# A change to a kernel

A Trainium2 kernel in Tile for eight cores. Each change is traced through the code before it is run; then its result is given, and at the end why.

## The inputs

From the reference program:

~~~python
kernel_name = 'mk_perceiver_d1_seqx_r4_83832b'
~~~

The reference program's inputs, by name, type and shape, before any split over the cores:

~~~text
x: bfloat16 [1, 256, 256]
ctx_1024: bfloat16 [1, 4096, 256]
L0_xattn_Wq: bfloat16 [256, 256]
L0_xattn_bq: bfloat16 [256]
L0_xattn_Wk: bfloat16 [256, 256]
L0_xattn_bk: bfloat16 [256]
L0_xattn_Wv: bfloat16 [256, 256]
L0_xattn_bv: bfloat16 [256]
L0_attn_w_qkv: bfloat16 [256, 768]
L0_attn_ln_w: bfloat16 [256]
L0_attn_w_proj: bfloat16 [256, 256]
L0_ffn_ln_g: bfloat16 [256]
L0_ffn_ln_b: bfloat16 [256]
L0_ffn_attn_w: bfloat16 [256, 256]
L0_ffn_attn_b: bfloat16 [256]
L0_ffn_gate_w: bfloat16 [256, 8]
L0_ffn_w1: bfloat16 [8, 256, 1024]
L0_ffn_b1: bfloat16 [8, 1024]
L0_ffn_w2: bfloat16 [8, 1024, 256]
L0_ffn_b2: bfloat16 [8, 256]
L0_ffn_next_w: bfloat16 [256, 256]
L0_ffn_next_b: bfloat16 [256]
~~~

## The kernel

This version passes the check below. Lines that stand in the diff are not repeated here, as marked.

~~~python
import numpy as np
import ml_dtypes
import concourse.bass as bass
from concourse import mybir
BF = mybir.dt.bfloat16
F32 = mybir.dt.float32
ACT = mybir.ActivationFunctionType
# ... lines 8 to 54 stand in the diff
    tab_np, msk_np, off = _tables()
    tab_d = nc.inline_tensor(tab_np, name="ktab")
    msk_d = nc.inline_tensor(msk_np, name="kmsk")
    GROUPS = [list(range(8))]
    with tc.sbuf_pool(name="sb", bufs=1) as sb, tc.psum_pool(name="ps", bufs=8) as ps:
        def T(shape, dt, name):
# ... lines 61 to 158 stand in the diff
            for dc in range(2):
                nc.tensor.matmul(pb[:, cc : cc + 1], wT[:, 1, dc, cc * 128 : cc * 128 + 128], colsb[:, dc : dc + 1], start=dc == 0, stop=dc == 1)
        nc.vector.tensor_scalar(bm[:], pb[:], 1.0 / 16, None, ALU.mult)
# ... lines 162 to 184 stand in the diff
            for ac in range(2):
# ... lines 186 to 350 stand in the diff
        pc = PS([1, 256])
        for a in range(2):
# ... lines 353 to 410 stand in the diff
~~~

## The check

Each version is built for the chip and then run in the instruction-level simulator with its race detector on. The run must end, and the outputs must be finite and agree with the reference within bounds. A version can fail by a data race, a semaphore race, a deadlock, NaN or inf, wrong values, a read of memory that it has not written, or a refusal by the build. The simulator fills memory that was never written with NaN and refuses most reads of bytes that still belong to an earlier tile. Tile gives a tile its slot at its first write; tiles of one tag take their slots in the order in which the code first writes them, while other ready work may be reordered; a deadlock over slots is found when the kernel is built.

## Change 1, to the kernel above

~~~diff
--- before.py
+++ after.py
@@ -8,47 +8,41 @@
 ALU = mybir.AluOpType
 AX = mybir.AxisListType
 def input_shard_spec():
+    eight = ("core_a", "core_b", "hbm")
     return {
-        "ctx_1024": (None, ("core_a", "core_b", "hbm"), None),
-        "L0_ffn_w1": (("core_b", "hbm"), None, None),
-        "L0_ffn_b1": (("core_b", "hbm"), None),
-        "L0_ffn_w2": (("core_b", "hbm"), None, None),
-        "L0_ffn_b2": (("core_b", "hbm"), None),
+        "ctx_1024": (None, eight, None),
+        "L0_ffn_w1": (eight, None, None),
+        "L0_ffn_b1": (eight, None),
+        "L0_ffn_w2": (eight, None, None),
+        "L0_ffn_b2": (eight, None),
     }
 def _tables():
     p = np.arange(128)
     parts = {}
-    parts["ident"] = np.eye(128)
-    comb = np.zeros((128, 98))
-    comb[p, 33 + 2 * (p % 16)] = 1.0
-    parts["comb"] = comb
+    parts["comb"] = np.concatenate(
+        [p[:, None] % 16 == np.arange(32)[None, :], p[:, None] % 16 + 16 == np.arange(32)[None, :]], axis=1
+    ) * 1.0
     parts["hmask"] = (p[:, None] // 16 == np.arange(8)[None, :]) * 0.25
-    parts["bmask"] = (p[:, None] // 32 == np.arange(64)[None, :] // 16) * 1.0
-    parts["perm"] = (p[:, None] == (p[None, :] ^ 16)) * 1.0
-    parts["seli"] = (p[:, None] % 32 == np.arange(32)[None, :]) * 1.0
+    parts["bmask"] = (p[:, None] // 16 == p[None, :] // 16) * 1.0
+    parts["seli"] = (p[:, None] % 16 == np.arange(16)[None, :]) * 1.0
+    parts["nmask"] = (p[:, None] // 16 % 2 == np.arange(2)[None, :]) * 1.0
     b1s = np.zeros((128, 256))
-    for k in range(16):
-        b1s[k, k * 16 : k * 16 + 16] = 1.0
+    for k in range(8):
+        b1s[k, k * 32 : k * 32 + 32] = 1.0
     parts["b1s"] = b1s
-    b2s = np.zeros((128, 32))
-    for k in range(2):
-        b2s[k, k * 16 : k * 16 + 16] = 1.0
-    parts["b2s"] = b2s
     off, cols, o = {}, [], 0
     for k, v in parts.items():
         off[k] = (o, o + v.shape[1])
         cols.append(v)
         o += v.shape[1]
     tab = np.concatenate(cols, axis=1)
-    if tab.shape[1] % 2:
-        tab = np.pad(tab, ((0, 0), (0, 1)))
-    msk = np.zeros((2, 128, 64))
-    i = p % 32
-    l = np.arange(32)
-    for par in range(2):
-        msk[par, :, :32] = np.where(l[None, :] <= i[:, None], 0.0, -1e30)
-        msk[par, :, 32:] = 0.0 if par == 1 else -1e30
-    return tab.astype(ml_dtypes.bfloat16), msk.astype(ml_dtypes.bfloat16), off
+    msk = np.zeros((4, 128, 4, 2, 16))
+    i = p % 16
+    for q in range(4):
+        for r4 in range(4):
+            ok = 16 * r4 + np.arange(16)[None, :] <= 16 * q + i[:, None]
+            msk[q, :, r4, :, :] = np.where(ok, 0.0, -1e30)[:, None, :]
+    return tab.astype(ml_dtypes.bfloat16), msk.reshape(4, 128, 128).astype(ml_dtypes.bfloat16), off
 def kernel(tc, ins, outs):
     nc = tc.nc
     out = outs[0]
@@ -61,98 +55,112 @@
             return sb.tile(shape, dt, name=name)
         def PS(shape, dt=F32, name="pt"):
             return ps.tile(shape, dt, name=name, tag="ps")
+        def wload(eng, t, name):
+            eng.dma_start(out=t, in_=ins[name].rearrange("(k p) c -> p k c", p=128))
+        nc.scalar.preload_act_table_set("natural_log_exp_and_others")
+        wqk = T([128, 2, 2, 256], BF, "wqk")
         x_sb = T([128, 2, 256], BF, "x_sb")
-        nc.sync.dma_start(out=x_sb[:], in_=ins["x"].rearrange("o (p n) c -> (o p) n c", n=2))
-        tab = T([128, tab_np.shape[1]], BF, "tab")
-        wqk = T([128, 2, 2, 256], BF, "wqk")
-        nc.scalar.dma_start(out=wqk[:, 0], in_=ins["L0_xattn_Wq"].rearrange("(k p) c -> p k c", p=128))
-        nc.scalar.dma_start(out=wqk[:, 1], in_=ins["L0_xattn_Wk"].rearrange("(k p) c -> p k c", p=128))
-        nc.sync.dma_start(out=tab[:], in_=tab_d[:, :])
+        xf = ins["x"].rearrange("o s c -> (o s) c")
+        nc.sync.dma_start(out=x_sb[:], in_=xf.rearrange("(n p) c -> p n c", n=2))
+        wload(nc.scalar, wqk[:, 0], "L0_xattn_Wq")
+        wload(nc.sync, wqk[:, 1], "L0_xattn_Wk")
         ctx = T([128, 4, 256], BF, "ctx")
-        nc.sync.dma_start(out=ctx[:], in_=ins["ctx_1024"].rearrange("o (p n) c -> (o p) n c", n=4))
-        wv = T([128, 2, 256], BF, "wv")
-        nc.sync.dma_start(out=wv[:], in_=ins["L0_xattn_Wv"].rearrange("(k p) c -> p k c", p=128))
+        nc.scalar.dma_start(out=ctx[:], in_=ins["ctx_1024"].rearrange("o (p n) c -> (o p) n c", n=4))
+        warm = T([128, 512], BF, "warm")
+        nc.vector.memset(warm[:], 0.0)
+        ones = T([128, 128], BF, "ones")
+        nc.vector.memset(ones[:], 1.0)
+        eps5 = T([128, 1], F32, "eps5")
+        nc.vector.memset(eps5[:], 1e-5)
+        eps6 = T([128, 1], F32, "eps6")
+        nc.vector.memset(eps6[:], 1e-6)
+        eps10 = T([128, 1], F32, "eps10")
+        nc.vector.memset(eps10[:], 1e-10)
+        v = T([128, 4, 257], BF, "v")
+        nc.vector.memset(v[:, :, 256:257], 1.0)
+        identt = T([128, 128], BF, "identt")
+        nc.gpsimd.affine_select(out=identt[:], in_=ones[:], pattern=[[-1, 128]], compare_op=ALU.is_equal, fill=0.0, base=0, channel_multiplier=1)
+        ident = identt[:]
         rows = T([8, 128], BF, "rows")
         for k, nm in enumerate(["L0_xattn_bq", "L0_attn_ln_w", "L0_ffn_ln_g", "L0_ffn_ln_b"]):
             nc.gpsimd.dma_start(out=rows[2 * k : 2 * k + 2, :], in_=ins[nm].rearrange("(a p) -> a p", p=128))
+        wv = T([128, 2, 256], BF, "wv")
+        wload(nc.sync, wv[:], "L0_xattn_Wv")
+        tab = T([128, tab_np.shape[1]], BF, "tab")
+        nc.sync.dma_start(out=tab[:], in_=tab_d[:, :])
         wqkv = T([128, 2, 768], BF, "wqkv")
-        nc.sync.dma_start(out=wqkv[:], in_=ins["L0_attn_w_qkv"].rearrange("(k p) c -> p k c", p=128))
+        wload(nc.sync, wqkv[:], "L0_attn_w_qkv")
+        bvb = T([32, 256], BF, "bvb")
+        nc.gpsimd.dma_start(out=bvb[:], in_=ins["L0_xattn_bv"][:].partition_broadcast(32))
+        pid = nc.sync.partition_id()
+        xg = T([32, 256], BF, "xg")
+        nc.sync.dma_start(out=xg[:].rearrange("(n r) c -> n r c", n=2), in_=xf.rearrange("(n p) c -> n p c", n=2)[:, bass.ds(pid * 16, 16), :])
+        mask = T([128, 128], BF, "mask")
+        nc.sync.dma_start(out=mask[:], in_=msk_d[bass.ds(pid % 4, 1), :, :].rearrange("o p c -> (o p) c"))
         aw = T([128, 2, 256], BF, "aw")
-        nc.sync.dma_start(out=aw[:], in_=ins["L0_ffn_attn_w"].rearrange("(k p) c -> p k c", p=128))
-        bvb = T([64, 256], BF, "bvb")
-        nc.gpsimd.dma_start(out=bvb[:], in_=ins["L0_xattn_bv"][:].partition_broadcast(64))
-        pid = nc.sync.partition_id()
-        xg = T([64, 256], BF, "xg")
-        xf = ins["x"].rearrange("o s c -> (o s) c")
-        nc.sync.dma_start(out=xg[0:32, :], in_=xf[bass.ds(pid * 32, 32), :])
-        sib = pid // 2 * 64 + (1 - pid % 2) * 32
-        nc.sync.dma_start(out=xg[32:64, :], in_=xf[bass.ds(sib, 32), :])
-        mask = T([128, 64], BF, "mask")
-        nc.sync.dma_start(out=mask[:], in_=msk_d[bass.ds(pid % 2, 1), :, :].rearrange("o p c -> (o p) c"))
+        wload(nc.sync, aw[:], "L0_ffn_attn_w")
         wp = T([128, 2, 256], BF, "wp")
-        nc.sync.dma_start(out=wp[:], in_=ins["L0_attn_w_proj"].rearrange("(k p) c -> p k c", p=128))
+        wload(nc.sync, wp[:], "L0_attn_w_proj")
         abr = T([1, 256], BF, "abr")
-        nc.sync.dma_start(out=abr[:], in_=ins["L0_ffn_attn_b"].rearrange("(o c) -> o c", o=1))
-        b1r = T([16, 128], BF, "b1r")
-        nc.sync.dma_start(out=b1r[:], in_=ins["L0_ffn_b1"].rearrange("e (f p) -> (e f) p", p=128))
-        b2r = T([2, 256], BF, "b2r")
-        nc.sync.dma_start(out=b2r[:], in_=ins["L0_ffn_b2"][:, :])
+        nc.gpsimd.dma_start(out=abr[:], in_=ins["L0_ffn_attn_b"].rearrange("(o c) -> o c", o=1))
+        b1r = T([8, 128], BF, "b1r")
+        nc.gpsimd.dma_start(out=b1r[:], in_=ins["L0_ffn_b1"].rearrange("e (f p) -> (e f) p", p=128))
+        b2r = T([1, 256], BF, "b2r")
+        nc.gpsimd.dma_start(out=b2r[:], in_=ins["L0_ffn_b2"][:, :])
         nbr = T([1, 256], BF, "nbr")
-        nc.sync.dma_start(out=nbr[:], in_=ins["L0_ffn_next_b"].rearrange("(o c) -> o c", o=1))
-        w1 = T([128, 2, 2, 1024], BF, "w1")
-        w2 = T([128, 2, 8, 256], BF, "w2")
-        for e in range(2):
-            nc.sync.dma_start(out=w1[:, e], in_=ins["L0_ffn_w1"][e].rearrange("(k p) c -> p k c", p=128))
-        for e in range(2):
-            nc.sync.dma_start(out=w2[:, e], in_=ins["L0_ffn_w2"][e].rearrange("(k p) c -> p k c", p=128))
+        nc.gpsimd.dma_start(out=nbr[:], in_=ins["L0_ffn_next_b"].rearrange("(o c) -> o c", o=1))
+        w1 = T([128, 2, 1024], BF, "w1")
+        nc.sync.dma_start(out=w1[:], in_=ins["L0_ffn_w1"].rearrange("e (k p) c -> p (e k) c", p=128))
+        w2 = T([128, 8, 256], BF, "w2")
         nw = T([128, 2, 256], BF, "nw")
-        nc.sync.dma_start(out=nw[:], in_=ins["L0_ffn_next_w"].rearrange("(k p) c -> p k c", p=128))
         def c_(name, rows_=128):
             a, b = off[name]
             return tab[:rows_, a:b]
-        ident = c_("ident")
-        eps5 = T([128, 1], F32, "eps5")
-        nc.gpsimd.memset(eps5[:], 1e-5)
-        eps6 = T([128, 1], F32, "eps6")
-        nc.gpsimd.memset(eps6[:], 1e-6)
-        eps10 = T([128, 1], F32, "eps10")
-        nc.gpsimd.memset(eps10[:], 1e-10)
-        ones = T([128, 128], BF, "ones")
-        nc.gpsimd.memset(ones[:], 1.0)
-        vbd = T([128, 4, 64], BF, "vbd")
-        nc.gpsimd.memset(vbd[:], 0.0)
+        pw = PS([128, 512])
+        for _ in range(5):
+            nc.tensor.matmul(pw[:], warm[:, 0:128], warm[:], start=True, stop=True)
         def rsqrt(dst, src, eps_t, scale=1.0, n=128):
             nc.scalar.activation(dst, src, ACT.Ln, bias=eps_t[:n, :], scale=scale)
             nc.scalar.activation(dst, dst, ACT.Exp, scale=-0.5)
-        xn = T([128, 2, 256], BF, "xn")
+        xc = T([128, 2, 256], BF, "xc")
         st = T([128, 2, 6], F32, "st")
         mv = T([128, 2, 2], F32, "mv")
-        rs = T([128, 2, 1], F32, "rs")
+        rs = T([128, 2], F32, "rs")
+        dg = T([128, 2, 128], BF, "dg")
         for n in range(2):
             nc.vector.bn_stats(st[:, n], x_sb[:, n])
+        for n in range(2):
             nc.vector.bn_aggr(mv[:, n], st[:, n])
-        rsqrt(rs[:, :, 0], mv[:, :, 1], eps5)
-        for n in range(2):
-            nc.vector.tensor_scalar(xn[:, n], x_sb[:, n], mv[:, n, 0:1], rs[:, n], ALU.subtract, ALU.mult)
+        rsqrt(rs[:], mv[:, :, 1], eps5)
+        for n in range(2):
+            nc.vector.tensor_scalar(xc[:, n], x_sb[:, n], mv[:, n, 0:1], None, ALU.subtract)
+        for n in range(2):
+            nc.vector.tensor_scalar(dg[:, n], ident, rs[:, n : n + 1], None, ALU.mult)
         wT = T([128, 2, 2, 256], BF, "wT")
         for w in range(2):
             pt = PS([128, 2, 256], BF)
             for dc in range(2):
                 for ac in range(2):
                     nc.tensor.transpose(pt[:, dc, ac * 128 : ac * 128 + 128], wqk[:, w, ac, dc * 128 : dc * 128 + 128], ident)
-            (nc.scalar.copy if w == 0 else nc.vector.tensor_copy)(wT[:, w], pt[:])
-        cols = T([128, 8], F32, "cols")
-        colsb = T([128, 8], BF, "colsb")
-        pt = PS([128, 8], BF)
-        nc.tensor.transpose(pt[:], rows[:], ident[:8, :8])
-        nc.vector.tensor_copy(colsb[:], pt[:])
-        nc.vector.tensor_copy(cols[:], pt[:])
+            nc.scalar.copy(wT[:, w], pt[:])
         m_sb = T([128, 2, 256], BF, "m_sb")
         pm = PS([128, 2, 256])
         for ac in range(2):
             for dc in range(2):
                 nc.tensor.matmul(pm[:, ac], wT[:, 0, dc, ac * 128 : ac * 128 + 128], wT[:, 1, dc], start=dc == 0, stop=dc == 1)
         nc.scalar.mul(m_sb[:], pm[:], 1.0 / 16)
+        xT = T([128, 2, 2, 128], BF, "xT")
+        pt = PS([128, 2, 2, 128])
+        for n in range(2):
+            for ac in range(2):
+                nc.tensor.matmul(pt[:, ac, n], xc[:, n, ac * 128 : ac * 128 + 128], dg[:, n], start=True, stop=True)
+        nc.vector.tensor_copy(xT[:], pt[:])
+        cols = T([128, 8], F32, "cols")
+        colsb = T([128, 8], BF, "colsb")
+        ptc = PS([128, 8], BF)
+        nc.tensor.transpose(ptc[:], rows[:], ident[:8, :8])
+        nc.vector.tensor_copy(colsb[:], ptc[:])
+        nc.vector.tensor_copy(cols[:], ptc[:])
         bm = T([128, 2], F32, "bm")
         pb = PS([128, 2])
         for cc in range(2):
@@ -162,23 +170,9 @@
         ctxT = T([128, 2, 4, 128], BF, "ctxT")
         for cc in range(2):
             pt = PS([128, 4, 128], BF)
-            for n in range(4):
-                nc.tensor.transpose(pt[:, n], ctx[:, n, cc * 128 : cc * 128 + 128], ident)
+            for k in range(4):
+                nc.tensor.transpose(pt[:, k], ctx[:, k, cc * 128 : cc * 128 + 128], ident)
             (nc.scalar.copy if cc == 0 else nc.vector.tensor_copy)(ctxT[:, cc], pt[:])
-        v = T([128, 4, 256], BF, "v")
-        for h in range(2):
-            pv = PS([128, 2, 256])
-            for k in range(2):
-                n = 2 * h + k
-                for cc in range(2):
-                    nc.tensor.matmul(pv[:, k], ctxT[:, cc, n], wv[:, cc], start=cc == 0, stop=cc == 1)
-            nc.scalar.copy(v[:, 2 * h : 2 * h + 2], pv[:])
-        xT = T([128, 2, 2, 128], BF, "xT")
-        pt = PS([128, 2, 2, 128], BF)
-        for n in range(2):
-            for ac in range(2):
-                nc.tensor.transpose(pt[:, ac, n], xn[:, n, ac * 128 : ac * 128 + 128], ident)
-        nc.vector.tensor_copy(xT[:], pt[:])
         qk = T([128, 2, 2, 128], BF, "qk")
         pq = PS([128, 2, 256])
         for cc in range(2):
@@ -186,165 +180,186 @@
                 nc.tensor.matmul(pq[:, cc], m_sb[:, ac, cc * 128 : cc * 128 + 128], xT[:, ac], start=ac == 0, stop=ac == 1)
         nc.vector.tensor_scalar(qk[:, 0], pq[:, 0], bm[:, 0:1], None, ALU.add)
         nc.scalar.activation(qk[:, 1], pq[:, 1], ACT.Identity, bias=bm[:, 1:2])
-        nmax = T([128, 2], F32, "nmax")
-        lsum = T([128, 2], F32, "lsum")
-        pexp = T([128, 2, 512], BF, "pexp")
-        pT = T([128, 2, 4, 128], BF, "pT")
+        nmb = T([128, 2], BF, "nmb")
+        sts = []
         for n in range(2):
             s = PS([128, 512])
             for cc in range(2):
                 nc.tensor.matmul(s[:], qk[:, cc, n], ctxT[:, cc], start=cc == 0, stop=cc == 1)
-            nc.vector.tensor_reduce(nmax[:, n : n + 1], s[:], AX.X, ALU.max, negate=True)
-            nc.scalar.activation(pexp[:, n], s[:], ACT.Exp, bias=nmax[:, n : n + 1], accum_out=lsum[:, n : n + 1])
-        nmall = T([128, 8, 2], F32, "nmall")
+            nc.vector.tensor_reduce(nmb[:, n : n + 1], s[:], AX.X, ALU.max, negate=True)
+        for n in range(2):
+            sT = PS([128, 4, 128])
+            sts.append(sT)
+            for k in range(4):
+                for cc in range(2):
+                    nc.tensor.matmul(sT[:, k], ctxT[:, cc, k], qk[:, cc, n], start=k == 0 and cc == 0, stop=False, skip_group_check=True)
+        for h in range(2):
+            pv = PS([128, 2, 256])
+            for k in range(2):
+                for cc in range(2):
+                    nc.tensor.matmul(pv[:, k], ctxT[:, cc, 2 * h + k], wv[:, cc], start=cc == 0, stop=cc == 1)
+            nc.scalar.copy(v[:, 2 * h : 2 * h + 2, 0:256], pv[:])
+        pT = T([128, 2, 4, 128], BF, "pT")
+        for n in range(2):
+            nc.tensor.matmul(sts[n][:], nmb[:, n : n + 1].to_broadcast([128, 128]), ident.unsqueeze(1).to_broadcast([128, 4, 128]), start=False, stop=True, skip_group_check=True)
+            nc.scalar.activation(pT[:, n], sts[n][:], ACT.Exp)
+        nmall = T([128, 8, 2], BF, "nmall")
         with tc.collective(replica_groups=GROUPS, shared_outs=[nmall[:]], sems=1) as cc_:
             (recv,) = cc_.sems
-            inc = cc_.remote_dma_broadcast_einops(nmall[:], nmax[:], remote_sem=recv, repeat="R p f -> S p R f")
+            inc = cc_.remote_dma_broadcast_einops(nmall[:], nmb[:], remote_sem=recv, repeat="R p f -> S p R f")
             cc_.wait_inc(recv, inc, acquire=[nmall[:]])
         ngm = T([128, 2], F32, "ngm")
         nc.vector.tensor_reduce(ngm[:], nmall[:].rearrange("p r n -> p n r"), AX.X, ALU.min)
-        wdf = T([128, 2], F32, "wdf")
-        nc.vector.tensor_sub(wdf[:], ngm[:], nmax[:])
-        stat = T([128, 4], BF, "stat")
-        nc.scalar.activation(stat[:, 0:2], wdf[:], ACT.Exp)
-        wgt = T([128, 4], F32, "wgt")
-        nc.vector.tensor_copy(wgt[:, 0:2], stat[:, 0:2])
-        nc.vector.tensor_mul(stat[:, 2:4], lsum[:], wgt[:, 0:2])
-        psw = PS([128, 4])
-        nc.tensor.matmul(psw[:], c_("perm"), stat[:], start=True, stop=True)
-        pTs = T([128, 2, 4, 128], BF, "pTs")
-        for n in range(2):
-            pt = PS([128, 4, 128], BF)
+        wgt = T([128, 2], F32, "wgt")
+        nc.vector.tensor_sub(wgt[:], ngm[:], nmb[:])
+        nc.scalar.activation(wgt[:], wgt[:], ACT.Exp)
+        obuf = T([128, 2, 258], BF, "obuf")
+        nc.gpsimd.memset(obuf[:, :, 257:258], 0.0)
+        for n in range(2):
+            po = PS([128, 257])
             for k in range(4):
-                nc.tensor.transpose(pt[:, k], pexp[:, n, k * 128 : k * 128 + 128], ident)
-            (nc.scalar.copy if n == 0 else nc.vector.tensor_copy)(pT[:, n], pt[:])
-            sw = pt[:].rearrange("p k (a s r) -> p (k a) s r", s=2, r=16)[:, :, ::-1]
-            (nc.scalar.copy if n == 0 else nc.vector.tensor_copy)(pTs[:, n].rearrange("p k (a s r) -> p (k a) s r", s=2, r=16), sw)
-        obuf = T([128, 4, 258], BF, "obuf")
-        nc.gpsimd.memset(obuf[:, :, 257:258], 0.0)
-        nc.vector.tensor_copy(obuf[:, 0:2, 256], stat[:, 2:4])
-        nc.vector.tensor_copy(wgt[:, 2:4], psw[:, 0:2])
-        nc.vector.tensor_copy(obuf[:, 2:4, 256], psw[:, 2:4])
-        for ab in range(2):
-            po = PS([128, 2, 256])
-            for n in range(2):
-                for k in range(4):
-                    lhs = (pT, pTs)[ab][:, n, k]
-                    nc.tensor.matmul(po[:, n], lhs, v[:, k], start=k == 0, stop=k == 3)
-            j = 2 * ab
-            nc.vector.tensor_scalar(obuf[:, j, 0:256], po[:, 0], wgt[:, j : j + 1], None, ALU.mult)
-            nc.scalar.mul(obuf[:, j + 1, 0:256], po[:, 1], wgt[:, j + 1 : j + 2])
-        rbuf = T([128, 4, 258], BF, "rbuf")
+                nc.tensor.matmul(po[:], pT[:, n, k], v[:, k], start=k == 0, stop=k == 3)
+            if n == 0:
+                nc.vector.tensor_scalar(obuf[:, n, 0:257], po[:], wgt[:, n : n + 1], None, ALU.mult)
+            else:
+                nc.scalar.mul(obuf[:, n, 0:257], po[:], wgt[:, n : n + 1])
+        rbuf = T([128, 2, 258], BF, "rbuf")
         with tc.collective(replica_groups=GROUPS, shared_outs=[rbuf[:]], sems=1) as cc_:
             (recv,) = cc_.sems
             inc = cc_.remote_dma_broadcast_einops(rbuf[:], obuf[:], remote_sem=recv, rearrange="R (S r) b f -> S (R r) b f")
             cc_.wait_inc(recv, inc, acquire=[rbuf[:]])
-        px = PS([64, 257])
+        nc.gpsimd.tensor_copy(w2[0:1, 0, 0:1], rbuf[0:1, 0, 0:1])
+        nc.sync.dma_start(out=w2[:], in_=ins["L0_ffn_w2"].rearrange("e (k p) c -> p (e k) c", p=128))
+        wload(nc.sync, nw[:], "L0_ffn_next_w")
+        px = PS([32, 257])
         ca, _ = off["comb"]
-        for j in range(4):
-            o = 33 - (j // 2 * 32 + j % 2)
-            nc.tensor.matmul(px[:], tab[:, ca + o : ca + o + 64], rbuf[:, j, 0:257], start=j == 0, stop=j == 3)
+        for n in range(2):
+            nc.tensor.matmul(px[:], tab[:, ca + 32 * n : ca + 32 * n + 32], rbuf[:, n, 0:257], start=n == 0, stop=n == 1)
         nc.gpsimd.tensor_add(xg[:], xg[:], bvb[:])
-        rl = T([64, 1], F32, "rl")
+        rl = T([32, 1], F32, "rl")
         nc.vector.reciprocal(rl[:], px[:, 256:257])
-        x1 = T([64, 256], F32, "x1")
+        x1 = T([32, 256], F32, "x1")
         nc.vector.scalar_tensor_tensor(x1[:], px[:, 0:256], rl[:], xg[:], ALU.mult, ALU.add)
-        def stats(src, n, name):
-            s6 = T([n, 6], F32, name + "s6")
-            m2 = T([n, 2], F32, name + "m2")
+        def stats(src, name):
+            s6 = T([32, 6], F32, name + "s6")
+            m2 = T([32, 2], F32, name + "m2")
             nc.vector.bn_stats(s6[:], src)
             nc.vector.bn_aggr(m2[:], s6[:])
             return m2
-        m2 = stats(x1[:], 64, "a")
-        r1 = T([64, 1], F32, "r1")
-        rsqrt(r1[:], m2[:, 1:2], eps5, n=64)
-        x1n = T([64, 256], BF, "x1n")
-        nc.vector.tensor_scalar(x1n[:], x1[:], m2[:, 0:1], r1[:], ALU.subtract, ALU.mult)
+        m2 = stats(x1[:], "a")
+        r1 = T([32, 1], F32, "r1")
+        rsqrt(r1[:], m2[:, 1:2], eps5, n=32)
+        x1c = T([32, 256], BF, "x1c")
+        nc.vector.tensor_scalar(x1c[:], x1[:], m2[:, 0:1], None, ALU.subtract)
+        d1 = T([32, 32], BF, "d1")
+        nc.vector.tensor_scalar(d1[:], ident[:32, :32], r1[:], None, ALU.mult)
         x1b = T([32, 256], BF, "x1b")
-        nc.gpsimd.tensor_copy(x1b[:], x1[0:32, :])
-        pt = PS([128, 2, 64], BF)
+        nc.gpsimd.tensor_copy(x1b[:], x1[:])
+        pt = PS([128, 2, 32])
         for ac in range(2):
-            nc.tensor.transpose(pt[:, ac], x1n[:, ac * 128 : ac * 128 + 128], ident[:64, :64])
-        x1T = T([128, 2, 2, 64], BF, "x1T")
-        nc.vector.tensor_copy(x1T[:, :, 0], pt[:])
-        nc.scalar.copy(x1T[:, :, 1], pt[:])
-        pqk = PS([128, 2, 96])
+            nc.tensor.matmul(pt[:, ac], x1c[:, ac * 128 : ac * 128 + 128], d1[:], start=True, stop=True)
+        x1T = T([128, 2, 32], BF, "x1T")
+        nc.vector.tensor_copy(x1T[:], pt[:])
+        x1Ta = T([128, 2, 8, 32], BF, "x1Ta")
+        with tc.collective(replica_groups=GROUPS, shared_outs=[x1Ta[:]], sems=1) as cc_:
+            (recv,) = cc_.sems
+            inc = cc_.remote_dma_broadcast_einops(x1Ta[:], x1T[:], remote_sem=recv, repeat="R p a t -> S p a R t")
+            cc_.wait_inc(recv, inc, acquire=[x1Ta[:]])
+        pqk = PS([128, 2, 64])
+        for w in (1, 0):
+            for dc in range(2):
+                for ac in range(2):
+                    nc.tensor.matmul(pqk[:, dc, w * 32 : w * 32 + 32], wqkv[:, ac, w * 256 + dc * 128 : w * 256 + dc * 128 + 128], x1T[:, ac], start=ac == 0, stop=ac == 1)
+        sq = T([128, 2, 64], BF, "sq")
+        nc.scalar.activation(sq[:], pqk[:], ACT.Square)
+        pss = PS([128, 64])
+        for dc in range(2):
+            nc.tensor.matmul(pss[:], ones[:], sq[:, dc], start=dc == 0, stop=dc == 1)
+        lss = T([128, 64], F32, "lss")
+        rqk = T([128, 64], BF, "rqk")
+        nc.scalar.activation(lss[:], pss[:], ACT.Ln, bias=eps6[:], scale=1.0 / 256)
+        nc.scalar.activation(rqk[:], lss[:], ACT.Exp, scale=-0.5)
+        krk = T([128, 8, 32], BF, "krk")
+        with tc.collective(replica_groups=GROUPS, shared_outs=[krk[:]], sems=1) as cc_:
+            (recv,) = cc_.sems
+            inc = cc_.remote_dma_broadcast_einops(krk[:], rqk[:, 32:64], remote_sem=recv, repeat="R p t -> S p R t")
+            cc_.wait_inc(recv, inc, acquire=[krk[:]])
+        lw2 = T([128, 2], F32, "lw2")
+        nc.gpsimd.tensor_mul(lw2[:], cols[:, 2:4], cols[:, 2:4])
+        hm = T([128, 2, 8], BF, "hm")
+        for dc in range(2):
+            nc.gpsimd.tensor_scalar(hm[:, dc], c_("hmask"), lw2[:, dc : dc + 1], None, ALU.mult)
+        qn = T([128, 2, 32], BF, "qn")
+        nc.vector.tensor_mul(qn[:], pqk[:, :, 0:32], rqk[:, 0:32].unsqueeze(1).to_broadcast([128, 2, 32]))
+        qbd = T([128, 2, 2, 8, 16], BF, "qbd")
+        for hc in range(2):
+            nc.vector.tensor_mul(
+                qbd[:, hc],
+                qn[:, hc].rearrange("p (n i) -> p n i", n=2).unsqueeze(2).to_broadcast([128, 2, 8, 16]),
+                hm[:, hc].unsqueeze(1).unsqueeze(3).to_broadcast([128, 2, 8, 16]),
+            )
+        nmk = T([128, 2], F32, "nmk")
+        nc.gpsimd.tensor_copy(nmk[:], c_("nmask"))
+        hpe = nc.tensor.partition_id() // 4
+        hdv = nc.vector.partition_id() // 4
+        x1Tf = x1Ta[:].rearrange("p a r t -> p a (r t)")
+        pk = PS([128, 2, 128])
         for dc in range(2):
             for ac in range(2):
-                nc.tensor.matmul(pqk[:, dc, 32:96], wqkv[:, ac, 256 + dc * 128 : 384 + dc * 128], x1T[:, ac, 0], start=ac == 0, stop=ac == 1)
-        for dc in range(2):
-            for ac in range(2):
-                nc.tensor.matmul(pqk[:, dc, 0:32], wqkv[:, ac, dc * 128 : 128 + dc * 128], x1T[:, ac, 0, 0:32], start=ac == 0, stop=ac == 1)
+                nc.tensor.matmul(pk[:, dc], wqkv[:, ac, 256 + dc * 128 : 384 + dc * 128], x1Tf[:, ac, bass.ds(hpe * 128, 128)], start=ac == 0, stop=ac == 1)
         pv = PS([128, 256])
         for ac in range(2):
-            nc.tensor.matmul(pv[:], x1T[:, ac].rearrange("p a b -> p (a b)"), wqkv[:, ac, 512:768], start=ac == 0, stop=ac == 1)
-        sq = T([128, 2, 96], BF, "sq")
-        nc.scalar.activation(sq[:], pqk[:], ACT.Square)
-        kT = T([128, 2, 64], BF, "kT")
-        nc.vector.tensor_copy(kT[:], pqk[:, :, 32:96])
-        lw2 = T([128, 2], F32, "lw2")
-        nc.gpsimd.tensor_mul(lw2[:], cols[:, 2:4], cols[:, 2:4])
-        hm = T([128, 2, 8], F32, "hm")
-        for dc in range(2):
-            nc.gpsimd.tensor_scalar(hm[:, dc], c_("hmask"), lw2[:, dc : dc + 1], None, ALU.mult)
-        qbd = T([128, 2, 8, 32], BF, "qbd")
-        for dc in range(2):
-            nc.vector.tensor_mul(
-                qbd[:, dc],
-                pqk[:, dc, 0:32].unsqueeze(1).to_broadcast([128, 8, 32]),
-                hm[:, dc].unsqueeze(2).to_broadcast([128, 8, 32]),
-            )
-        prk = PS([128, 64])
-        for dc in range(2):
-            nc.tensor.matmul(prk[:], ones[:], sq[:, dc, 32:96], start=dc == 0, stop=dc == 1)
-        rk = T([128, 64], F32, "rk")
-        rsqrt(rk[:], prk[:], eps6, scale=1.0 / 256)
-        sqr = T([128, 2, 4, 32], BF, "sqr")
-        nc.gpsimd.tensor_copy(sqr[:], sq[:, :, 0:32].unsqueeze(2).to_broadcast([128, 2, 4, 32]))
-        prq = PS([128, 1])
-        for dc in range(2):
-            nc.tensor.matmul(prq[:], sqr[:, dc].rearrange("p a b -> p (a b)"), ones[:, 0:1], start=dc == 0, stop=dc == 1)
-        rq = T([128, 1], F32, "rq")
-        rsqrt(rq[:], prq[:], eps6, scale=1.0 / 256)
-        s2 = PS([128, 4, 64])
-        nc.tensor.matmul(s2[:], ident, mask[:].unsqueeze(1).to_broadcast([128, 4, 64]), start=True, stop=False, skip_group_check=True)
-        for b in range(4):
-            nc.tensor.matmul(s2[:, b], qbd[:, b // 2, (b % 2) * 4 : (b % 2) * 4 + 4].rearrange("p a b -> p (a b)"), kT[:, b // 2], start=False, stop=True, skip_group_check=True)
-        t2 = T([128, 4, 64], F32, "t2")
-        nc.vector.tensor_mul(t2[:], s2[:], rk[:].unsqueeze(1).to_broadcast([128, 4, 64]))
-        tm = T([128, 4], F32, "tm")
-        nc.vector.tensor_reduce(tm[:], t2[:], AX.X, ALU.max)
-        nc.vector.tensor_sub(t2[:], t2[:], tm[:].unsqueeze(2).to_broadcast([128, 4, 64]))
-        p2 = T([128, 4, 64], BF, "p2")
-        nc.scalar.activation(p2[:], t2[:], ACT.Exp, scale=rq[:])
-        l2 = T([128, 4], F32, "l2")
-        nc.vector.tensor_reduce(l2[:], p2[:], AX.X, ALU.add)
+            nc.tensor.matmul(pv[:], x1Tf[:, ac, bass.ds(hpe * 128, 128)], wqkv[:, ac, 512:768], start=ac == 0, stop=ac == 1)
+        kT = T([128, 2, 128], BF, "kT")
+        krkf = krk[:].rearrange("p r t -> p (r t)")
+        for dc in range(2):
+            nc.vector.tensor_mul(kT[:, dc], pk[:, dc], krkf[:, bass.ds(hdv * 128, 128)])
+        vbd = T([128, 2, 2, 128], BF, "vbd")
+        for n in range(2):
+            nc.scalar.mul(vbd[:, :, n], pv[:].rearrange("p (a b) -> p a b", a=2), nmk[:, n : n + 1])
+        s2 = []
+        for hc in range(2):
+            s = PS([128, 4, 2, 16])
+            s2.append(s)
+            nc.tensor.matmul(s[:], ident, mask[:].rearrange("p (a b c) -> p a b c", a=4, b=2), start=True, stop=False, skip_group_check=True)
+        for hc in range(2):
+            for n in range(2):
+                nc.tensor.matmul(s2[hc][:, :, n], qbd[:, hc, n].rearrange("p a b -> p (a b)"), kT[:, hc].rearrange("p (a b c) -> p a b c", a=4, b=2)[:, :, n], start=False, stop=True, skip_group_check=True)
+        tm = T([128, 2, 2], F32, "tm")
+        t2 = T([128, 2, 4, 2, 16], F32, "t2")
+        p2 = T([128, 2, 4, 2, 16], BF, "p2")
+        l2 = T([128, 2, 2], F32, "l2")
+        for hc in range(2):
+            nc.vector.tensor_reduce(tm[:, hc], s2[hc][:].rearrange("p a n r -> p n a r"), AX.XY, ALU.max)
+        for hc in range(2):
+            nc.vector.tensor_sub(t2[:, hc], s2[hc][:], tm[:, hc].unsqueeze(1).unsqueeze(3).to_broadcast([128, 4, 2, 16]))
+            nc.scalar.activation(p2[:, hc], t2[:, hc], ACT.Exp)
+        p2T = T([128, 2, 128], BF, "p2T")
+        ym = T([128, 2, 2, 128], BF, "ym")
+        pos = []
+        for hc in range(2):
+            pt = PS([128, 128], BF)
+            nc.tensor.transpose(pt[:], p2[:, hc].rearrange("p a n r -> p (a n r)"), ident)
+            nc.scalar.copy(p2T[:, hc], pt[:])
+        for hc in range(2):
+            nc.vector.tensor_reduce(l2[:, hc], p2[:, hc].rearrange("p a n r -> p n a r"), AX.XY, ALU.add)
         nc.vector.reciprocal(l2[:], l2[:])
-        bmr = T([128, 4, 64], F32, "bmr")
-        nc.vector.tensor_mul(bmr[:], c_("bmask").unsqueeze(1).to_broadcast([128, 4, 64]), l2[:].unsqueeze(2).to_broadcast([128, 4, 64]))
-        pvv = pv[:].rearrange("p (a b c) -> p a b c", a=2, b=2)
-        vbv = vbd[:].rearrange("p (a b) c -> p a b c", b=2)
-        nc.scalar.copy(vbv[0:64, :, 0], pvv[0:64, :, 0])
-        nc.scalar.copy(vbv[64:128, :, 1], pvv[64:128, :, 1])
-        pt = PS([128, 2, 128], BF)
-        for a in range(2):
-            nc.tensor.transpose(pt[:, a], p2[:, 2 * a : 2 * a + 2].rearrange("p a b -> p (a b)"), ident)
-        p2T = T([128, 2, 128], BF, "p2T")
-        nc.scalar.copy(p2T[:], pt[:])
-        po = PS([128, 4, 64])
-        for a in range(2):
-            nc.tensor.matmul(po[:, 2 * a : 2 * a + 2], p2T[:, a], vbd[:, 2 * a : 2 * a + 2], start=True, stop=True)
-        ym = T([128, 4, 64], BF, "ym")
-        nc.vector.tensor_mul(ym[:], po[:], bmr[:])
-        py = PS([128, 2, 32])
-        for a in range(2):
-            nc.tensor.matmul(py[:, a], ym[:, 2 * a : 2 * a + 2].rearrange("p a b -> p (a b)"), c_("seli"), start=True, stop=True)
+        selr = T([128, 2, 2, 16], BF, "selr")
+        nc.vector.tensor_mul(selr[:], c_("seli").unsqueeze(1).unsqueeze(1).to_broadcast([128, 2, 2, 16]), l2[:].unsqueeze(3).to_broadcast([128, 2, 2, 16]))
+        for hc in range(2):
+            po = PS([128, 2, 128])
+            nc.tensor.matmul(po[:], p2T[:, hc], vbd[:, hc], start=True, stop=True)
+            nc.vector.tensor_mul(ym[:, hc], po[:], c_("bmask").unsqueeze(1).to_broadcast([128, 2, 128]))
+        py = PS([128, 2, 2, 16])
+        for hc in range(2):
+            for n in range(2):
+                nc.tensor.matmul(py[:, hc, n], ym[:, hc, n], selr[:, hc, n], start=True, stop=True)
         yT = T([128, 2, 32], BF, "yT")
-        nc.vector.tensor_copy(yT[:], py[:])
+        nc.vector.tensor_copy(yT[:], py[:].rearrange("p a n i -> p a (n i)"))
         px2 = PS([32, 256])
-        nc.tensor.matmul(px2[:], ident[:32, :32], x1b[:], start=True, stop=False)
-        for a in range(2):
-            nc.tensor.matmul(px2[:], yT[:, a], wp[:, a], start=False, stop=a == 1)
+        nc.tensor.matmul(px2[:], ident[:32, :32], x1b[:], start=True, stop=False, skip_group_check=True)
+        for a in range(2):
+            nc.tensor.matmul(px2[:], yT[:, a], wp[:, a], start=False, stop=True, skip_group_check=True)
         gw = T([128, 2, 256], BF, "gw")
         for a in range(2):
             nc.gpsimd.tensor_scalar(gw[:, a], aw[:, a], cols[:, 4 + a : 5 + a], None, ALU.mult)
@@ -353,58 +368,64 @@
             nc.tensor.matmul(pc[:], colsb[:, 6 + a : 7 + a], aw[:, a], start=a == 0, stop=a == 1)
         cvec = T([1, 256], BF, "cvec")
         nc.vector.tensor_add(cvec[:], pc[:], abr[:])
-        x2 = T([32, 256], F32, "x2")
-        nc.scalar.copy(x2[:], px2[:])
-        m3 = stats(px2[:], 32, "b")
+        m3 = stats(px2[:], "b")
         rz = T([32, 2], F32, "rz")
-        rsqrt(rz[:, 0:1], m3[:, 1:2], eps5, n=32)
-        rsqrt(rz[:, 1:2], m3[:, 1:2], eps10, scale=1.0 + 1e-5, n=32)
-        xc = T([32, 256], BF, "xc")
-        nc.vector.tensor_scalar(xc[:], px2[:], m3[:, 0:1], None, ALU.subtract)
+        nc.scalar.activation(rz[:, 0:1], m3[:, 1:2], ACT.Ln, bias=eps5[:32, :])
+        nc.scalar.activation(rz[:, 1:2], m3[:, 1:2], ACT.Ln, bias=eps10[:32, :], scale=1.0 + 1e-5)
+        nc.scalar.activation(rz[:], rz[:], ACT.Exp, scale=-0.5)
+        nc.scalar.preload_act_table(ACT.Gelu)
+        x2c = T([32, 256], BF, "x2c")
+        nc.vector.tensor_scalar(x2c[:], px2[:], m3[:, 0:1], None, ALU.subtract)
         dz = T([32, 2, 32], BF, "dz")
-        for a in range(2):
-            nc.vector.tensor_scalar(dz[:, a], ident[:32, :32], rz[:, a : a + 1], None, ALU.mult)
+        nc.vector.tensor_mul(dz[:], ident[:32, :32].unsqueeze(1).to_broadcast([32, 2, 32]), rz[:].unsqueeze(2).to_broadcast([32, 2, 32]))
         pz = PS([128, 2, 64])
         for a in range(2):
-            nc.tensor.matmul(pz[:, a], xc[:, a * 128 : a * 128 + 128], dz[:].rearrange("p a b -> p (a b)"), start=True, stop=True)
+            nc.tensor.matmul(pz[:, a], x2c[:, a * 128 : a * 128 + 128], dz[:].rearrange("p a b -> p (a b)"), start=True, stop=True)
         zT = T([128, 2, 64], BF, "zT")
         nc.vector.tensor_copy(zT[:], pz[:])
         pxa = PS([128, 2, 32])
         for dc in range(2):
-            nc.tensor.matmul(pxa[:, dc], cvec[0:1, dc * 128 : dc * 128 + 128], ones[0:1, 0:32], start=True, stop=False)
-            nc.tensor.matmul(pxa[:, dc], ident, zT[:, dc, 0:32], start=False, stop=False)
+            nc.tensor.matmul(pxa[:, dc], cvec[0:1, dc * 128 : dc * 128 + 128], ones[0:1, 0:32], start=dc == 0, stop=False, skip_group_check=True)
+        ph = PS([128, 8, 32])
+        nc.tensor.matmul(ph[:].rearrange("p f t -> p (f t)"), b1r[:], c_("b1s", 8), start=True, stop=False, skip_group_check=True)
+        pyT = PS([128, 2, 32])
+        for a in range(2):
+            nc.tensor.matmul(pyT[:, a], b2r[0:1, a * 128 : a * 128 + 128], ones[0:1, 0:32], start=a == 0, stop=False, skip_group_check=True)
+        pf = PS([128, 2, 32])
+        for a in range(2):
+            nc.tensor.matmul(pf[:, a], nbr[0:1, a * 128 : a * 128 + 128], ones[0:1, 0:32], start=a == 0, stop=False, skip_group_check=True)
+        for dc in range(2):
+            nc.tensor.matmul(pxa[:, dc], ident, zT[:, dc, 0:32], start=False, stop=False, skip_group_check=True)
             for a in range(2):
-                nc.tensor.matmul(pxa[:, dc], gw[:, a, dc * 128 : dc * 128 + 128], zT[:, a, 32:64], start=False, stop=a == 1)
+                nc.tensor.matmul(pxa[:, dc], gw[:, a, dc * 128 : dc * 128 + 128], zT[:, a, 32:64], start=False, stop=a == 1, skip_group_check=True)
         xa = T([128, 2, 32], BF, "xa")
         nc.vector.tensor_copy(xa[:], pxa[:])
-        hT = T([128, 2, 8, 16], BF, "hT")
-        ph = PS([128, 2, 8, 16])
-        nc.tensor.matmul(ph[:].rearrange("p e f t -> p (e f t)"), b1r[:], c_("b1s", 16), start=True, stop=False, skip_group_check=True)
-        for e in range(2):
-            for f in range(8):
+        hT = T([128, 8, 32], BF, "hT")
+        for g in range(2):
+            for f in range(4 * g, 4 * g + 4):
                 for a in range(2):
-                    nc.tensor.matmul(ph[:, e, f], w1[:, e, a, f * 128 : f * 128 + 128], xa[:, a, e * 16 : e * 16 + 16], start=False, stop=a == 1, skip_group_check=True)
-            nc.scalar.activation(hT[:, e], ph[:, e], ACT.Gelu)
-        pyT = PS([128, 2, 32])
-        for a in range(2):
-            nc.tensor.matmul(pyT[:, a], b2r[:, a * 128 : a * 128 + 128], c_("b2s", 2), start=a == 0, stop=False, skip_group_check=True)
-        for e in range(2):
+                    nc.tensor.matmul(ph[:, f], w1[:, a, f * 128 : f * 128 + 128], xa[:, a], start=False, stop=a == 1, skip_group_check=True)
+            nc.scalar.activation(hT[:, 4 * g : 4 * g + 4], ph[:, 4 * g : 4 * g + 4], ACT.Gelu)
+        for f in range(8):
             for a in range(2):
-                for f in range(8):
-                    nc.tensor.matmul(pyT[:, a, e * 16 : e * 16 + 16], w2[:, e, f, a * 128 : a * 128 + 128], hT[:, e, f], start=False, stop=f == 7, skip_group_check=True)
+                nc.tensor.matmul(pyT[:, a], w2[:, f, a * 128 : a * 128 + 128], hT[:, f], start=False, stop=f == 7, skip_group_check=True)
         yfT = T([128, 2, 32], BF, "yfT")
         nc.vector.tensor_copy(yfT[:], pyT[:])
-        pf = PS([32, 256])
-        nc.tensor.matmul(pf[:], ones[0:1, 0:32], nbr[:], start=True, stop=False)
-        for a in range(2):
-            nc.tensor.matmul(pf[:], yfT[:, a], nw[:, a], start=False, stop=a == 1)
-        gf = T([32, 256], F32, "gf")
-        nc.scalar.activation(gf[:], pf[:], ACT.Gelu)
+        for oc in range(2):
+            for a in range(2):
+                nc.tensor.matmul(pf[:, oc], nw[:, a, oc * 128 : oc * 128 + 128], yfT[:, a], start=False, stop=a == 1, skip_group_check=True)
+        gT = T([128, 2, 32], BF, "gT")
+        nc.scalar.activation(gT[:], pf[:], ACT.Gelu)
+        for a in range(2):
+            nc.tensor.matmul(px2[:, a * 128 : a * 128 + 128], gT[:, a], ident, start=False, stop=True, skip_group_check=True)
         res = T([32, 256], BF, "res")
-        nc.vector.tensor_add(res[:], gf[:], x2[:])
+        nc.vector.tensor_copy(res[:, 0:128], px2[:, 0:128])
+        nc.scalar.copy(res[:, 128:256], px2[:, 128:256])
         every = T([32, 8, 256], BF, "every")
         with tc.collective(replica_groups=GROUPS, shared_outs=[every[:]], sems=1) as cc_:
             (recv,) = cc_.sems
             inc = cc_.remote_dma_broadcast_einops(every[:], res[:], remote_sem=recv, repeat="R p f -> S p R f")
             cc_.wait_inc(recv, inc, acquire=[every[:]])
-        nc.sync.dma_start(out=out.rearrange("o (r p) f -> (o p) r f", p=32), in_=every[:])
+        ov = out.rearrange("o (n s r) f -> (o n) r s f", n=2, s=8)
+        for n in range(2):
+            (nc.sync, nc.scalar)[n].dma_start(out=ov[n], in_=every[16 * n : 16 * n + 16])
~~~

### Trace

1. Diff, in order.
- Shard spec: FFN weights eight ways. `_tables`: new `comb`, `bmask`, `seli`, `nmask`, `b1s`; `ident`, `perm`, `b2s` gone; mask `[4,128,128]`.
- Loads: x as `(n p)`, new `xg`, `identt` by `affine_select`, one expert per core, `w2`/`nw` loaded later.
- Stage 1: diagonal matmuls replace normalise and transpose; scores formed transposed with `nmb` added by matmul; `v` gains a ones column; `obuf`/`rbuf` have two slots.
- Stage 2: two new collectives (`x1Ta`, `krk`), register-indexed operands, per-half masks.
- FFN: biases opened early in `pxa`, `ph`, `pyT`, `pf`; the final sum goes into `px2`; two output DMAs.

2. Row ownership. `rearrange="R (S r) b f -> S (R r) b f"` gives core S partitions 16S..16S+15 of each n, that is rows n·128+16S+r. `comb` maps p%16 to output r for n=0 and to 16+r for n=1. For core 5, p=37 (R=2, r=5): n=0 goes to row 5, n=1 to row 21. `xg` takes source rows n·128+16·pid+r in that order. The output view `(n s r)`, with `every[16*n:16*n+16]`, inverts it.

3. Do experts still match? The old core held rows 32·pid+16e and two experts out of a four-way shard: chunk j met expert j%8, taking core_a as the major axis. The new core holds chunks pid and 8+pid, and expert pid. The mapping agrees. `w1` becomes `[128,2,1024]`, `b1r` `[8,128]`, and `b1s[k, 32k:32k+32]` fits `ph[128,8,32]`.

4. The `xg` destination: `xg[:].rearrange("(n r) c -> n r c", n=2)`. Its dim 1 steps one partition, and the Trainium skill's DMA page warns that a non-leading dim stepping partitions is mis-addressed on the chip, with the partition taken from dim 0. Here the two dims form one unbroken walk: 16 rows times r joins n, so they equal a single 32-partition dim. Whether the lowering joins them is not in the printed lines. If it does not, and the simulator follows the chip, partitions 1 to 15 and 17 to 31 stay unwritten before `nc.gpsimd.tensor_add(xg...)`. This stays open.

5. Identity: value p−j, `is_equal`, keep 1.0 else 0.0. `ones` is written by a vector memset first. Every `ident` reader uses `identt`; no reader of the removed table entries remains.

6. Diagonal form: `matmul(pt[:, ac, n], xc[:, n, ...], dg[:, n])` yields xc[j,c]·rs[j], the transposed normalised x. `pt` is 2·2·128·4 = 2048 bytes, one bank. Each `start=True` clears bits, but every group is one matmul and data is kept.

7. Transposed scores. For k=0, cc=0 start clears the bank; cc=1 adds; k=1, cc=0 finds clear bits and overwrites, cc=1 adds; k=3 likewise. The written-bits rule on the Trainium skill's PSUM page supports this. The closing matmul has lhsT `nmb` broadcast and a tiled `ident`: out[m,k,j] = nmb[j], the negated maximum of query j. `sT` is 2048 bytes. Does bf16 rounding of `nmb` hurt? The same rounded value enters `wgt` = exp(ngm − nmb), so it cancels against the denominator.

8. Denominator: `v[:, :, 256:257]` is 1.0 and the copies write only 0:256, so `po[:,256]` is the sum. `po` spans 1028 bytes. `obuf` column 257 comes from the memset, so the exchange sends no unwritten bytes.

9. `w2[0:1,0,0:1]` is copied from `rbuf`, then the DMA rewrites all of `w2`. The write-after-write holds the load back; the matmuls read after it.

10. Second attention, core 5: q=1, `hpe`=1. Columns 128..255 of `x1Tf` are cores 4..7, each with t = n·16+i, so column order is (r4, n, i). For half n that is rows n·128+64..n·128+127, one 64-row block. The mask allows 16·r4+l ≤ 16q+i. The queries in `qbd[:, hc, n]` have row h·16+i; the output slice `s2[hc][:, :, n]` matches the rhs `[128,4,16]`. Key partition p has p//16%2 = n, matching `nmask`. `po` separates n; `bmask` keeps the head's own 16 dims; `selr` sums heads and divides by `l2`.

11. Norms: `ones` sums squares on all partitions, so `rqk` is the same in each; columns 32:64 are k and are sent as `krk`. `qn` uses columns 0:32. Both carry the weight through `lw2` in `hm`, with 0.25 in `hmask`.

12. Register operands: `hpe` is computed on the tensor engine and `hdv` on the vector engine, each used only there. The largest offset is 128, width 128, within 256.

13. Can slots deadlock? Tag `ps` has eight. Around the scores, `sts` waits only for `nmb` and `ident`, while the two `pv` tiles retire by scalar copies. At the end `px2`, `pc`, `pz`, `pxa`, `ph`, `pyT`, `pf` make seven. `px2` lives to the last copy and no eighth later tile needs its slot.

14. Early biases: in `pxa`, dc=0 clears, dc=1 overwrites clear columns, and later matmuls add. `pyT` and `pf` follow the same pattern. In `ph` one start covers all 256 columns. Each tile has its own bank, so no other start clears it.

15. `px2`: start by `x1b`, add `yT` twice, read by `stats` and `x2c`, then gT^T·ident adds gelu in columns a·128. Its bits are still set, and the hardware allows a synchronised mid-group read. Scalar and vector both read `px2` for `res`; same-bank accesses of two engines within a tensor are serialised by Tile.

16. Operand legality. Each vector op has at most one PSUM tensor, and gpsimd touches only SBUF. Transposes write bf16 tiles. The bf16 `tensor_reduce` output is a maximum, not a sum; the summing reduction `l2` stays F32. After `preload_act_table(ACT.Gelu)` no Ln or Exp follows in code.

17. Five collectives each write a buffer of a `bufs=1` pool with its own name, once, and each read follows `wait_inc(..., acquire=...)`. No buffer is refilled, so a remote write meets no older reader.

18. Weighing. The arithmetic, row mapping, written bits and slots agree. The riskiest new access is the split-partition view of `xg`; the line nearest to closing it is `xf.rearrange("(n p) c -> n p c", n=2)[:, bass.ds(pid * 16, 16), :]`, whose order matches the unbroken 32-partition walk. If that view were mis-addressed, unwritten `xg` rows would be met first. The forecast is a pass, with that doubt kept.

Verdict before the run: it passes the check (chance of passing: 66 in 100).

### Result

The version read memory that it had not written, or went out of bounds.

~~~text
concourse.bass_interp.WorkerFailure: Worker process crashed during simulation: 2 (exit code 1), 3 (exit code 1), 5 (exit code 1), 6 (exit code 1), 7 (exit code 1), 8 (exit code 1)
Worker 2 raised ValueError: xg_137: access pattern [[4096, 2], [1, 4096]] at element offset 0, with 2-byte elements, spans bytes [0, 8192) of each partition, counted from the tensor's first byte there, but the tensor's bytes there are [0, 512). On trn2 a run past the end does not wrap into the next partition: it lands on whatever is allocated after the tensor in the same one. Keep the access inside the tensor, or allocate one tensor that covers the whole range
(The other workers' errors are in this exception's `raised`, and on stderr.)
~~~

## Trying a fix

Step 4 found it. The `[4096, 2]` dim is n with a step of 16 rows of `xg`; `[1, 4096]` is 16 · 256 elements in one partition, or 8192 bytes against 512. A repair must make every DMA's leading `xg` dim step one partition.

~~~diff
--- before.py
+++ after.py
@@ -95,5 +95,6 @@
         pid = nc.sync.partition_id()
         xg = T([32, 256], BF, "xg")
-        nc.sync.dma_start(out=xg[:].rearrange("(n r) c -> n r c", n=2), in_=xf.rearrange("(n p) c -> n p c", n=2)[:, bass.ds(pid * 16, 16), :])
+        for n in range(2):
+            nc.sync.dma_start(out=xg[16 * n : 16 * n + 16, :], in_=xf[bass.ds(pid * 16 + n * 128, 16), :])
         mask = T([128, 128], BF, "mask")
         nc.sync.dma_start(out=mask[:], in_=msk_d[bass.ds(pid % 4, 1), :, :].rearrange("o p c -> (o p) c"))
~~~

Each load now writes 16 partitions of `xg` with 512 bytes in each, and the two together cover all 32. The source rows are n·128 + 16·pid onward, ending at 256 for core 7, so the row order stays. The added risk is small: one more load and an added constant in the offset. A second fault in the new collectives, register-indexed operands or written bits could still be hidden, since every core stopped early. Chance of passing: 77 in 100.

The patched version passed the check.

The run confirms that the two slice loads cure the fault at its line, and that no second fault that the check can find was hidden behind it; the patched version was not run on a chip. The demand before the diff that a leading `xg` dim "step one partition" is stricter than the rule for a DMA, which asks that every partition be reached through dim 0; the two slices meet both. It gives up nothing of the change, only splitting one load in two. The forecast's "since every core stopped early" is not shown: the failure lists six workers, and 1 and 4 are not among them. No other place needs the mend.

## Why change 1 failed

By the DMA page of the Trainium skill, an SBUF access takes its partition from dim 0 alone, and later steps run on inside that partition. Before the change, `xg[0:32, :]` and `xg[32:64, :]` kept all partitions in dim 0.

A chip would be harmed, by the skill page: bytes behind `xg` would be overwritten, and partitions 1 to 15 and 17 to 31 would not receive their rows before `nc.gpsimd.tensor_add(xg[:], xg[:], bvb[:])`.

The trace in hindsight. Step 4 found the right line and the right warning, then left it open: "Whether the lowering joins them is not in the printed lines." Its sentence that n and r "equal a single 32-partition dim" is false for the view as written. The rule it cited already decides a view whose partitions are split over dims 0 and 1, and nothing in the printed line rejoins them. In flat order n and r are contiguous, but so are r and c, and the message shows that second pair joined.

Step 4 also named only the unwritten partitions and missed the overrun, which multiplying out r and c would have shown.

Step 18 then let the "unbroken 32-partition walk" nearly close the risk. That walk exists only in flat indexing, which the chip does not follow. It also named the source expression as the line nearest to closing the doubt, though the source cannot decide how the destination is addressed. It expected unwritten `xg` rows to be met first, but the message refuses the DMA's own access to `xg`.

The row order of steps 2 and 4 holds: the patched version loads the same rows into the same partitions and passes.

To carry over. When a change makes a DMA address an SBUF tile through a rearrange that splits the partition axis over two dims, multiply out the later dims, step times count, and compare that reach with the bytes of one partition. A walk that is contiguous in flat order does not make such a view legal.
